# Spreading the late constant setup of the Vector engine (segment flags, expert bias split, expand mask) over the chunk steps of the next-to-last node group

A Trainium2 kernel in raw Bass, reviewed for correctness before it was run.

## The reference

~~~python
import numpy as np
import jax
import jax.numpy as jnp
def _softmax(x, axis=-1):
    return jax.nn.softmax(x, axis=axis)
def _gelu(x):
    return jax.nn.gelu(x, approximate=True)
def _silu(x):
    return jax.nn.silu(x)
def _sigmoid(x):
    return jax.nn.sigmoid(x)
def _layernorm(x, axis=-1, eps=1e-05):
    m = jnp.mean(x, axis=axis, keepdims=True)
    v = jnp.var(x, axis=axis, keepdims=True)
    return (x - m) / jnp.sqrt(v + eps)
def _scatter_add(tgt, idx, src, axis=0):
    return tgt.at[idx].add(src)
def _segment_sum(src, seg, n):
    return jax.ops.segment_sum(src, seg, n)
kernel_name = 'mk_gnn_ffn_d1_gnn_r64_75e456'
def setup_inputs(seed: int=0):
    np.random.seed(seed)
    _w = jnp.asarray
    def _rec_inputs():
        import jax
        import jax.numpy as jnp
        _gk = jax.random.key(seed)
        x = -0.0003019 + 1 * jax.random.normal(jax.random.fold_in(_gk, 1), (10000, 1024), jnp.float32)
        src = jax.random.randint(jax.random.fold_in(_gk, 2), (5000,), 0, 10000, jnp.int32)
        dst = jax.random.randint(jax.random.fold_in(_gk, 3), (5000,), 0, 10000, jnp.int32)
        _o = jnp.argsort(dst, stable=True)
        src = src[_o]
        dst = dst[_o]
        return (x, src, dst)
    x, src, dst = _rec_inputs()
    def _L0_gnn_setup():
        import jax, jax.numpy as jnp
        import numpy as np
        N = 20000
        E = 5000
        IN = 1024
        HID = 256
        H = 4
        D = HID // H
        OUT = 1024
        EPS = 1e-06
        NEG_SLOPE = 0.2
        key = jax.random.key(seed)
        ks = jax.random.split(key, 8)
        x = jax.random.normal(ks[0], (N, IN), dtype=jnp.float32)
        edge_index = jax.random.randint(ks[1], (2, E), 0, N, dtype=jnp.int64)
        s = 0.02
        return {'x': x, 'edge_index': edge_index, 'rms_w': jnp.ones((IN,), dtype=jnp.float32), 'W_down': jax.random.normal(ks[2], (IN, HID), dtype=jnp.float32) * s, 'Wl': jax.random.normal(ks[3], (HID, HID), dtype=jnp.float32) * s, 'Wr': jax.random.normal(ks[4], (HID, HID), dtype=jnp.float32) * s, 'att': jax.random.normal(ks[5], (H, D), dtype=jnp.float32) * s, 'W_up': jax.random.normal(ks[6], (HID, OUT), dtype=jnp.float32) * s}
    _L0_gnn_all = _L0_gnn_setup()
    _L0_gnn_in = {k: v for k, v in _L0_gnn_all.items() if k in ('rms_w', 'W_down', 'Wl', 'Wr', 'att', 'W_up')}
    del _L0_gnn_all
    def _L0_ffn_setup():
        import jax, jax.numpy as jnp
        import numpy as np
        D_MODEL = 1024
        D_HIDDEN = 64
        NUM_EXPERT = 8
        TOP_K = 2
        B, N = (1, 128)
        def _expert_mlp(x, W1, b1, W2, b2, W3, b3):
            h = jax.nn.gelu(jnp.einsum('bnd,dh->bnh', x, W1) + b1, approximate=False)
            h = jax.nn.gelu(jnp.einsum('bnh,hk->bnk', h, W2) + b2, approximate=False)
            return jnp.einsum('bnh,hd->bnd', h, W3) + b3
        key = jax.random.key(seed)
        ks = jax.random.split(key, 8)
        s1 = 1.0 / np.sqrt(D_MODEL)
        s2 = 1.0 / np.sqrt(D_HIDDEN)
        return {'x': jax.random.normal(ks[0], (B, N, D_MODEL), jnp.float32), 'expert_tokens': jax.random.normal(ks[1], (NUM_EXPERT, D_MODEL), jnp.float32), 'W1': jax.random.normal(ks[2], (NUM_EXPERT, D_MODEL, D_HIDDEN), jnp.float32) * s1, 'b1': jnp.zeros((NUM_EXPERT, D_HIDDEN), jnp.float32), 'W2': jax.random.normal(ks[3], (NUM_EXPERT, D_HIDDEN, D_HIDDEN), jnp.float32) * s2, 'b2': jnp.zeros((NUM_EXPERT, D_HIDDEN), jnp.float32), 'W3': jax.random.normal(ks[4], (NUM_EXPERT, D_HIDDEN, D_MODEL), jnp.float32) * s2, 'b3': jnp.zeros((NUM_EXPERT, D_MODEL), jnp.float32)}
    _L0_ffn_all = _L0_ffn_setup()
    _L0_ffn_in = {k: v for k, v in _L0_ffn_all.items() if k in ('expert_tokens', 'W1', 'b1', 'W2', 'b2', 'W3', 'b3')}
    del _L0_ffn_all
    return {'x': x, 'src': src, 'dst': dst, 'L0_gnn_rms_w': _L0_gnn_in['rms_w'], 'L0_gnn_W_down': _L0_gnn_in['W_down'], 'L0_gnn_Wl': _L0_gnn_in['Wl'], 'L0_gnn_Wr': _L0_gnn_in['Wr'], 'L0_gnn_att': _L0_gnn_in['att'], 'L0_gnn_W_up': _L0_gnn_in['W_up'], 'L0_ffn_expert_tokens': _L0_ffn_in['expert_tokens'], 'L0_ffn_W1': _L0_ffn_in['W1'], 'L0_ffn_b1': _L0_ffn_in['b1'], 'L0_ffn_W2': _L0_ffn_in['W2'], 'L0_ffn_b2': _L0_ffn_in['b2'], 'L0_ffn_W3': _L0_ffn_in['W3'], 'L0_ffn_b3': _L0_ffn_in['b3']}
def reference(x, src, dst, L0_gnn_rms_w, L0_gnn_W_down, L0_gnn_Wl, L0_gnn_Wr, L0_gnn_att, L0_gnn_W_up, L0_ffn_expert_tokens, L0_ffn_W1, L0_ffn_b1, L0_ffn_W2, L0_ffn_b2, L0_ffn_W3, L0_ffn_b3):
    import jax
    import jax.numpy as jnp
    def _L0_gnn_ref(x, edge_index, rms_w, W_down, Wl, Wr, att, W_up):
        import jax, jax.numpy as jnp
        import numpy as np
        N = 20000
        E = 5000
        IN = 1024
        HID = 256
        H = 4
        D = HID // H
        OUT = 1024
        EPS = 1e-06
        NEG_SLOPE = 0.2
        n = x.shape[0]
        ms = jnp.mean(jnp.square(x), axis=-1, keepdims=True)
        x = x * jax.lax.rsqrt(ms + EPS) * rms_w
        x = x @ W_down
        loop = jnp.arange(n, dtype=edge_index.dtype)
        src = jnp.concatenate([edge_index[0], loop])
        dst = jnp.concatenate([edge_index[1], loop])
        xl = (x @ Wl).reshape(n, H, D)
        xr = (x @ Wr).reshape(n, H, D)
        msg = xl[src] + xr[dst]
        act = jnp.where(msg > 0, msg, NEG_SLOPE * msg)
        e = jnp.einsum('ehd,hd->eh', act, att)
        m = jax.ops.segment_max(e, dst, num_segments=n)
        p = jnp.exp(e - m[dst])
        denom = jax.ops.segment_sum(p, dst, num_segments=n)
        alpha = p / (denom[dst] + 1e-16)
        out = jax.ops.segment_sum(alpha[..., None] * xl[src], dst, num_segments=n)
        out = out.reshape(n, HID)
        return out @ W_up
    def _L0_ffn_ref(x, expert_tokens, W1, b1, W2, b2, W3, b3):
        import jax, jax.numpy as jnp
        import numpy as np
        D_MODEL = 1024
        D_HIDDEN = 64
        NUM_EXPERT = 8
        TOP_K = 2
        B, N = (1, 128)
        def _expert_mlp(x, W1, b1, W2, b2, W3, b3):
            h = jax.nn.gelu(jnp.einsum('bnd,dh->bnh', x, W1) + b1, approximate=False)
            h = jax.nn.gelu(jnp.einsum('bnh,hk->bnk', h, W2) + b2, approximate=False)
            return jnp.einsum('bnh,hd->bnd', h, W3) + b3
        scores = jnp.einsum('bnd,ed->bne', x, expert_tokens)
        _, topk_idx = jax.lax.top_k(scores, TOP_K)
        outputs = jnp.zeros_like(x)
        num_expert = W1.shape[0]
        for i in range(num_expert):
            w = jnp.mean((topk_idx == i).astype(x.dtype), axis=-1, keepdims=True)
            y = _expert_mlp(x, W1[i], b1[i], W2[i], b2[i], W3[i], b3[i])
            outputs = outputs + y * w
        return outputs
    edge_index = jnp.stack([src, dst])
    x = x + _L0_gnn_ref(_layernorm(x, axis=-1), edge_index, L0_gnn_rms_w, L0_gnn_W_down, L0_gnn_Wl, L0_gnn_Wr, L0_gnn_att, L0_gnn_W_up)
    x = x + _L0_ffn_ref(_layernorm(x, axis=-1)[None], L0_ffn_expert_tokens, L0_ffn_W1, L0_ffn_b1, L0_ffn_W2, L0_ffn_b2, L0_ffn_W3, L0_ffn_b3)[0]
    return x
_drawn_inputs = setup_inputs
def setup_inputs(seed=0):
    import zlib
    import numpy as np
    out = dict(_drawn_inputs(seed))
    spreads = {'L0_gnn_rms_w': (1.0, 0.2),
     'L0_ffn_b1': (0.0, 0.277),
     'L0_ffn_b2': (0.0, 0.1),
     'L0_ffn_b3': (0.0, 0.1)}
    factors = {'L0_gnn_Wr': 46.19, 'L0_gnn_att': 35.706}
    for name, (base, spread) in spreads.items():
        noise = np.random.default_rng([zlib.crc32(name.encode()), seed]).standard_normal(out[name].shape)
        drawn = base * np.exp(spread * noise) if base else spread * noise
        out[name] = jnp.asarray(drawn.astype(out[name].dtype))
    for name, factor in factors.items():
        out[name] = (out[name] * factor).astype(out[name].dtype)
    return out
~~~

## The kernel before

This version passed the check below.

Parts that the change does not touch are left out, as marked.

~~~python
from contextlib import ExitStack
import concourse.bass as bass
from concourse import mybir
N, D = 10000, 1024
E = 5000
HID, H = 256, 4
HD = HID // H
NE, EH = 8, 64
P, J = 125, 4
G = P * J
NG = N // G
KD = D // 128
KH = HID // 128
MF = NE * EH // 128
HALF = 512
NC = E // P
CG = 2
NBG = NC // CG
TD = 4
CB = 4
NB = NC // CB
SPLIT = 112
LN_EPS, RMS_EPS = 1e-5, 1e-6
SLOPE = 0.2
TABLE = N + E // 2
CPG = NC // NG
MAPW = 100
HV = HID + H
FAR = -1.0e38
F32, F32R, BF16, I32 = mybir.dt.float32, mybir.dt.float32r, mybir.dt.bfloat16, mybir.dt.int32
ALU = mybir.AluOpType
ACT = mybir.ActivationFunctionType
AX = mybir.AxisListType
# ... lines 34 to 37 left out
def build(nc, x, src, dst, rms_w, w_down, wl, wr, att, w_up, tok, w1, b1, w2, b2, w3, b3, out):
    ctx = ExitStack()
    with ctx:
        base = [(nc.sbuf_base + 31) // 32 * 32]
        origin = base[0]
        def put(name, shape, dt, at):
            return nc.alloc_sbuf_tensor_at(name, shape, dt, offset=origin + at)
        def run_of(at, *items):
            made = []
            for name, shape, dt in items:
# ... lines 48 to 53 left out
        def sem(name):
            return ctx.enter_context(nc.semaphore(name))
        psum = ctx.enter_context(nc.psum_tensor("psum", [128, 8 * HALF], F32))
        bank = [psum[:, HALF * i:HALF * (i + 1)] for i in range(8)]
        table = nc.dram_tensor("node_table", [TABLE, 2 * HID], F32)
        where_from = nc.dram_tensor("where_from", [N + P, 1], I32)
# ... lines 60 to 96 left out
        wlr_raw = put("wlr_raw", [128, KH, 2 * HID], F32, a_end - KH * 2 * HID * 4)
        (idx_rows, idx_f, tok_rows, b3_raw, b3_hi, b3_lo, expand_raw, own_rows, _) = run_of(
            at1,
            ("idx_rows", [2 * NC, 3, P + 1], I32), ("idx_f", [2 * NC, 3, P + 1], F32), ("tok_rows", [NE, D], F32),
            ("b3_raw", [2 * NE, D], F32), ("b3_hi", [2 * NE, D], F32R), ("b3_lo", [2 * NE, D], F32),
            ("expand_raw", [NE, NE * EH], F32), ("own_rows", [MAPW, N // MAPW], I32))
        xls, xld, dst_row, at4 = run_of(
            at2, ("xls", [P + 1, NC, HV], F32), ("xld", [P, NC, HID], F32), ("dst_row", [P + 1, E], I32))
        td, msg, at5 = run_of(
            at4, ("td", [P, TD, CG, 2 * HID], F32), ("msg", [P, 2, 2, CG, HID], F32))
        zmat, b_end = run_of(at5, ("zmat", [P, NC, NC], F32))
        max_t, seg, tips, tip_row, carried, carried_t, _ = run_of(
            at4, ("max_t", [2 * NC, 2, P], F32), ("seg", [2 * NC, 2, 2, P], F32), ("tips", [2 * NC, 2, 2], F32),
            ("tip_row", [H, 3, 2 * NC], F32), ("carried", [H, 2, 2 * NC + 1], F32), ("carried_t", [2 * NC, 2, H], F32))
        (smat, orow, tot, rden, lsb, carry, _) = run_of(
            at4,
            ("smat", [P + 1, 2, CB, P], F32), ("orow", [P, 2, CB, HID], F32), ("tot", [P, CB, H], F32),
            ("rden", [P, CB, H], F32), ("lsb", [NC, HV], F32), ("carry", [NC, HV], F32))
        (cx1, cxn, cxt_hi, cxt_lo, gl, h_hi, h_lo, agg, aggt_hi, aggt_lo, sc_t, w_t, score, beats, beats2, rank,
         wdup, c_end) = run_of(
            at3,
            ("cx1", [P, J, D], F32), ("cxn", [P, J, D], F32),
            ("cxt_hi", [128, 2, G], F32R), ("cxt_lo", [128, 2, G], F32R), ("gl", [128, MF, G], F32),
            ("h_hi", [128, MF, G], F32R), ("h_lo", [128, MF, G], F32R), ("agg", [P, J, HID], F32),
            ("aggt_hi", [128, KH, G], F32R), ("aggt_lo", [128, KH, G], F32R),
            ("sc_t", [128, G], F32), ("w_t", [2 * NE, G], F32R), ("score", [P, J, NE], F32),
            ("beats", [P, J, NE, NE], F32), ("beats2", [P, J, NE, NE], F32), ("rank", [P, J, NE], F32),
            ("wdup", [P, J, 2, NE], F32))
        at_cx0 = (nc.sbuf_usable_end - origin - J * D * 4) // 32 * 32
        cx = [put("cx0", [P, J, D], F32, at_cx0), cx1]
        assert c_end <= at_cx0
        assert origin + max(a_end, b_end, c_end, at3) <= nc.sbuf_usable_end, (a_end, b_end, c_end)
        consts = sem("consts")
        raw_idx, raw_small, raw_wa, raw_wlr, raw_wc = (
            sem("raw_idx"), sem("raw_small"), sem("raw_wa"), sem("raw_wlr"), sem("raw_wc"))
        raw_dst_row, raw_w3 = sem("raw_dst_row"), sem("raw_w3")
        setup_v, setup_t, setup_s, setup_p = sem("setup_v"), sem("setup_t"), sem("setup_s"), sem("setup_p")
        first_loaded = [sem(f"first_loaded{j}") for j in range(J)]
        ax_loaded = [sem("ax_loaded0"), sem("ax_loaded1")]
        a_bn, a_aggr, a_var, a_rstd, a_nb = sem("a_bn"), sem("a_aggr"), sem("a_var"), sem("a_rstd"), sem("a_nb")
        a_xn, a_tp, a_hi, a_lo, a_mm = sem("a_xn"), sem("a_tp"), sem("a_hi"), sem("a_lo"), sem("a_mm")
        a_hhi, a_hlo, a_lr = sem("a_hhi"), sem("a_hlo"), sem("a_lr")
        a_ev_s, a_ev_v = sem("a_ev_s"), sem("a_ev_v")
        t_stored = [sem("t_stored0"), sem("t_stored1")]
        gathered = [sem(f"gathered{t}") for t in range(TD)]
        b_split_s, b_split_v = sem("b_split_s"), sem("b_split_v")
        b_xld, b_leak, b_mul, b_red = sem("b_xld"), sem("b_leak"), sem("b_mul"), sem("b_red")
        b_max, b_max_t, b_seg, b_tip, b_carried, b_back, b_exp = (
            sem("b_max"), sem("b_max_t"), sem("b_seg"), sem("b_tip"), sem("b_carried"), sem("b_back"), sem("b_exp"))
        b_zsel, b_v, b_z, b_l, b_lsb = sem("b_zsel"), sem("b_v"), sem("b_z"), sem("b_l"), sem("b_lsb")
        b_sb, b_num, b_den, b_self, b_out = sem("b_sb"), sem("b_num"), sem("b_den"), sem("b_self"), sem("b_out")
        h_aggr, h_var, h_rstd, h_nb = sem("h_aggr"), sem("h_var"), sem("h_rstd"), sem("h_nb")
        wd_split, b_flags = sem("wd_split"), sem("b_flags")
        b_sum, b_slope = sem("b_sum"), sem("b_slope")
        b_mask, carry_put, w1_split_p = sem("b_mask"), sem("carry_put"), sem("w1_split_p")
        map_copied, map_put, map_loaded = sem("map_copied"), sem("map_put"), sem("map_loaded")
        rows_stored = [sem("rows_stored0"), sem("rows_stored1")]
        cx_loaded = [[sem(f"cx_loaded{par}_{j}") for j in range(J)] for par in range(2)]
        out_stored = [[sem(f"out_stored{par}_{j}") for j in range(J)] for par in range(2)]
        agg_loaded = sem("agg_loaded")
        c_tp, c_mm, c_atp, c_up, c_rs, c_w2, c_wtp, c_wx, c_w3 = (
            sem("c_tp"), sem("c_mm"), sem("c_atp"), sem("c_up"), sem("c_rs"), sem("c_w2"), sem("c_wtp"),
            sem("c_wx"), sem("c_w3"))
        c_hi, c_ahi, c_g1, c_h1hi, c_g2, c_h2hi, c_xn = (
            sem("c_hi"), sem("c_ahi"), sem("c_g1"), sem("c_h1hi"), sem("c_g2"), sem("c_h2hi"), sem("c_xn"))
        c_lo, c_alo, c_sc, c_h1lo, c_upv, c_w3v, c_rt, c_w, c_wt, c_wmul, c_h2lo = (
            sem("c_lo"), sem("c_alo"), sem("c_sc"), sem("c_h1lo"), sem("c_upv"), sem("c_w3v"), sem("c_rt"),
            sem("c_w"), sem("c_wt"), sem("c_wmul"), sem("c_h2lo"))
        c_h1lo_p = sem("c_h1lo_p")
        c_bn, c_aggr, c_var, c_rstd, c_nb = sem("c_bn"), sem("c_aggr"), sem("c_var"), sem("c_rstd"), sem("c_nb")
        turns, turns_p = sem("turns"), sem("turns_p")
        w3_split_s, w3_split_v = sem("w3_split_s"), sem("w3_split_v")
        x_g = x.rearrange("(g p j) d -> g p (j d)", p=P, j=J)
        out_g = out.rearrange("(g p j) d -> g p (j d)", p=P, j=J)
        t_g = table[0:N, :].rearrange("(g p j) d -> g p (j d)", p=P, j=J)
        t_half = table[:, :].rearrange("n (a d) -> (n a) d", a=2)
        t_edge = t_half[2 * N:2 * N + E, :].rearrange("(c p) d -> p c d", p=P)
        T_A, H_A, X_A = bank[0:4], bank[4:6], bank[6:8]
        ACC, T_C, Y = bank[0:4], bank[4:6], bank[6:8]
        UP_BANK = [Y[1]] * 5 + [Y[0], Y[1], Y[0]]
        DOWN_BANK = [ACC[0], ACC[1], Y[1], Y[0], ACC[2], ACC[3], Y[0], Y[1]]
        W2P = MF + 1
        KU = 4
        WEIGHTING = [(0, slice(0, G // 2)), (0, slice(G // 2, G))] + [(m, slice(0, G)) for m in range(1, MF)]
        def messages(par):
            return psum[0:P, 2 * CG * HID * par:2 * CG * HID * (par + 1)].rearrange(
                "p (k c d) -> p k c d", k=2, c=CG)
        def batches_of_gathers(engine, body):
# ... lines 185 to 189 left out
        FILL = 2 * CG * 16
        def wait_gathered(engine, b, t):
            wait(engine, gathered[t], FILL // TD * (b - t) + FILL)
        block = ctx.enter_context(nc.Block())
        def pairs(engine, body, last=NG):
            for par in range(2):
                body(par, par)
# ... lines 197 to 206 left out
        def _(sp):
# ... lines 208 to 220 left out
            sp.dma_start(wlr_raw[:, :, HID:], wr.rearrange("(k p) n -> p k n", p=128)).then_inc(raw_wlr, 16)
            sp.wait_ge(consts, 1)
            sp.dma_start(idx_rows[0:NC, 0, 0:P], src.rearrange("(c p) -> c p", p=P)).then_inc(raw_idx, 16)
            for r in (0, NC):
# ... lines 225 to 232 left out
            sp.dma_start(tok_rows[:, :], tok).then_inc(raw_small, 16)
            sp.dma_start(b3_raw[0:NE, :], b3).then_inc(raw_small, 16)
            sp.dma_start(b3_raw[NE:2 * NE, :], b3).then_inc(raw_small, 16)
            sp.dma_start(att_bc[:, :], att.rearrange("h d -> (h d)").partition_broadcast(P)).then_inc(raw_small, 16)
            sp.dma_start(b1c[:, :], b1.rearrange("(m a) h -> (a h) m", a=2),
# ... lines 238 to 245 left out
            sp.dma_start(from_idx[:, :, :],
                         where_from[0:N, :].rearrange("(g p j) a -> p g (j a)", p=P, j=J)).then_inc(map_loaded, 16)
            sp.wait_ge(setup_v, 13)
            sp.wait_ge(consts, 3)
            sp.dma_start(wup_raw[:, :, :], w_up.rearrange("(k p) n -> p k n", p=128)).then_inc(raw_wc, 16)
            for k in range(KD):
                sp.dma_start(w1_raw[:, k, :].rearrange("p (e h) -> p e h", e=NE),
                             w1[:, 128 * k:128 * (k + 1), :].rearrange("e p h -> p e h")).then_inc(raw_wc, 16)
            for par in range(2):
                sp.wait_ge(t_stored[par], 32 * (NG // 2))
            sp.wait_ge(b_xld, NBG)
            sp.dma_start(dst_row[:, :], dst.partition_broadcast(P + 1)).then_inc(raw_dst_row, 16)
# ... lines 258 to 274 left out
            for j in range(J):
                load_cx(1, 1, j)
            sp.wait_ge(consts, 4)
            w2_pairs = w2.rearrange("(m a) h k -> a h m k", a=2)
            for a in range(2):
# ... lines 280 to 295 left out
            for par in range(2):
                for j in range(J):
                    sp.wait_ge(out_stored[par][j], 16 * NG)
        @block.gpsimd
        def _(pool):
            pool.memset(idx_rows[:, :, :], -1)
            pool.memset(tok_st[:, :, :].bitcast(F32), 0.0)
            pool.memset(ident[:, :], 0.0).then_inc(consts, 1)
            pool.wait_ge(consts, 1)
            pool.affine_select(out=ident[:, :], in_=ident[:, :], compare_op=ALU.not_equal, fill=1.0, base=0,
                               pattern=[[-1, 128]], channel_multiplier=1).then_inc(consts, 1)
            pool.memset(neg_half[:, :], -0.5).then_inc(setup_p, 1)
            pool.memset(expand_raw[:, :], 1.0)
# ... lines 309 to 324 left out
            pool.affine_select(out=expand_raw[:, :], in_=expand_raw[:, :], compare_op=ALU.is_ge, fill=0.0,
                               base=EH - 1, pattern=[[-1, NE * EH]], channel_multiplier=EH).then_inc(consts, 1)
            pool.dma_start(where_from[0:N, :].rearrange("(p i) a -> p (i a)", p=MAPW), own_rows[:, :]
                           ).then_inc(map_put, 16)
# ... lines 329 to 331 left out
            def body(g, par):
                if has(g, 2):
                    rstd_a(g + 2, par)
                if isinstance(g, int) and g == 0:
                    pool.wait_ge(setup_v, 9)
                pool.wait_ge(map_put, 16 * (CPG * g + 1))
                pool.sem_inc(turns_p, 1)
# ... lines 339 to 342 left out
                for q in range(CPG):
                    pool.wait_ge(map_put, 16 * (CPG * g + q + 1))
                    pool.sem_inc(turns_p, 1)
                    pool.indirect_dma_start(
                        out=where_from[:, :], out_offset=bass.IndirectOffsetOnAxis(ap=idx_now[:, q:q + 1], axis=0),
                        in_=row_now[:, q:q + 1], in_offset=None).then_inc(map_put, 16)
            rstd_a(0, 0)
            rstd_a(1, 1)
            pairs(pool, body)
            for par in range(2):
                pool.wait_ge(t_stored[par], 32 * (NG // 2))
            pool.wait_ge(setup_v, 9)
            for b in range(NBG):
                t = b % TD
# ... lines 357 to 370 left out
            for n, (lo, raw, hi) in enumerate(((wup_lo, wup_raw, wup_hi), (w1_lo, w1_raw, w1_hi))):
                pool.wait_ge(b_split_s, n + 1)
                pool.tensor_tensor(lo[:, :, :], raw[:, :, :], hi[:, :, :].bitcast(F32), ALU.subtract
                                   ).then_inc(w1_split_p, 1)
            pool.wait_ge(b_exp, 1)
            with pool.Fori(0, NB) as b:
                rows = xld[:, bass.ds(CB * b, CB), :].rearrange("p c (h d) -> p c h d", h=H)
                pool.tensor_tensor(rows, rows,
                                   pexp[:, 1, :, bass.ds(CB * b, CB)].rearrange("p h c -> p c h").unsqueeze(3)
                                   .broadcast_to([P, CB, H, HD]), ALU.mult).then_inc(b_self, 1)
            pool.wait_ge(b_out, NB)
            pool.memset(w2_raw[:, :, :], 0.0).then_inc(consts, 1)
            def gather_rows(g):
                pool.tensor_copy(idx_now[:, :], from_idx[:, bass.ds(g, 1), :].rearrange("p g j -> p (g j)")
                                 ).then_inc(map_copied, 1)
                pool.wait_ge(map_copied, NG + 1 + g)
                pool.sem_inc(turns_p, 1)
                for j in range(J):
# ... lines 389 to 406 left out
            def body_c(g, par):
# ... lines 408 to 411 left out
                for m in range(1, MF):
                    pool.wait_ge(c_h1hi, MF * g + m + 1)
                    pool.tensor_tensor(h_lo[:, m, :], gl[:, m, :], h_hi[:, m, :].bitcast(F32),
                                       ALU.subtract).then_inc(c_h1lo_p, 1)
                if has(g, 1):
                    rstd_c(g + 1, 1 - par)
            pairs(pool, body_c)
        @block.scalar
        def _(act):
# ... lines 421 to 471 left out
            act.wait_ge(raw_wc, 16 * (1 + KD))
            act.activation(wup_hi[:, :, :], wup_raw[:, :, :], ACT.Copy).then_inc(b_split_s, 1)
            act.activation(w1_hi[:, :, :], w1_raw[:, :, :], ACT.Copy).then_inc(b_split_s, 1)
            def body_b(b, t):
                wait_gathered(act, b, t)
# ... lines 477 to 545 left out
        def _(dve):
# ... lines 547 to 559 left out
            def bias_of(g, par, rstd_sem, nb_sem):
                dve.wait_ge(rstd_sem, g + 1)
                dve.scalar_tensor_tensor(nbias[:, par, :], mv[:, par, :, 0], -1.0, rstd[:, par, :],
                                         ALU.mult, ALU.mult).then_inc(nb_sem, 1)
            def moments_a(g, par):
                moments(g, par, a_bn, a_aggr, a_var, 1.0 + RMS_EPS, LN_EPS * RMS_EPS)
# ... lines 566 to 577 left out
            def low(g, k):
                dve.wait_ge(a_hi, KD * g + k + 1)
                dve.tensor_tensor(axt_lo[:, k % 4, :], T_A[k % 4][:, 0:G], axt_hi[:, k % 4, :].bitcast(F32),
                                  ALU.subtract).then_inc(a_lo, 1)
            dve.wait_ge(raw_wa, 16 * 2)
            for k in range(KD):
                dve.tensor_scalar(wd_hi[:, k, :], wd_raw[:, k, :], rmsw[:, k:k + 1], None, ALU.mult
                                  ).then_inc(wd_split, 1)
            for k in range(KD):
                dve.wait_ge(wd_split, k + 1)
                last = dve.scalar_tensor_tensor(wd_lo[:, k, :], wd_raw[:, k, :], rmsw[:, k:k + 1],
                                                wd_hi[:, k, :].bitcast(F32), ALU.mult, ALU.subtract)
            last.then_inc(setup_v, 1)
            low(0, 0)
            low(0, 1)
            def indices_setup():
                dve.wait_ge(setup_t, 1)
                dve.tensor_scalar(src_idx[:, :], X_A[0][0:P, 0:NC], 2.0, None, ALU.mult)
                dve.tensor_copy(dst_idx[:, :], X_A[0][0:P, NC:2 * NC])
                dve.tensor_copy(dst_col[:, :], X_A[0][0:P + 1, NC:2 * NC])
                dve.tensor_copy(dst_next_col[:, :], X_A[0][0:P, 2 * NC:3 * NC]).then_inc(setup_v, 1)
                dve.tensor_copy(last_of_chunk[:, :], idx_f[0:NC, 1, P - 1:P])
                dve.tensor_tensor(flags[:, 0, 1:P], idx_f[:, 1, 1:P], idx_f[:, 1, 0:P - 1], ALU.not_equal)
                dve.tensor_tensor(flags[:, 0, 0:1], idx_f[:, 1, 0:1], idx_f[:, 1, P:P + 1], ALU.not_equal)
                dve.tensor_tensor(flags[:, 1, :], idx_f[:, 1, 0:P], idx_f[:, 2, 0:P], ALU.not_equal)
                dve.wait_ge(setup_p, 2)
                dve.tensor_copy(trash[:, :], scat_idx[:, 0:1]).then_inc(setup_v, 1)
                dve.wait_ge(setup_v, 5)
                dve.tensor_scalar(flags[:, :, :], flags[:, :, :], FAR, None, ALU.mult)
                dve.tensor_tensor(dst_next_col[:, :], dst_next_col[:, :], dst_col[0:P, :],
                                  ALU.is_equal).then_inc(setup_v, 1)
                dve.tensor_scalar(eq_last[:, :], dst_col[0:P, :], -1.0, trash[:, 0:1], ALU.mult, ALU.add
                                  ).then_inc(setup_v, 1)
                dve.wait_ge(setup_v, 7)
                dve.tensor_tensor(dst_next_col[:, :], dst_next_col[:, :], eq_last[:, :],
                                  ALU.mult).then_inc(setup_v, 1)
                dve.wait_ge(setup_v, 8)
                dve.tensor_tensor(scat_idx[:, :], dst_col[0:P, :], dst_next_col[:, :], ALU.add
                                  ).then_inc(setup_v, 1)
            def experts_setup():
                dve.wait_ge(setup_t, 2)
                tok_t = X_A[1][:, 0:KD * NE].rearrange("p (k e) -> p k e", e=NE)
                dve.tensor_copy(tok_st[:, :, 0:NE], tok_t).then_inc(setup_v, 1)
                dve.wait_ge(setup_v, 10)
                dve.tensor_tensor(tok_st[:, :, NE:2 * NE], tok_t, tok_st[:, :, 0:NE].bitcast(F32), ALU.subtract
                                  ).then_inc(setup_v, 1)
            def bias_setup():
                dve.tensor_tensor_scan(through[:, 0, :], flags[:, 0, :], flags[:, 0, :], 0.0, ALU.min, ALU.min)
                dve.tensor_tensor_scan(through[:, 1, ::-1], flags[:, 1, ::-1], flags[:, 1, ::-1], 0.0, ALU.min,
                                       ALU.min).then_inc(b_flags, 1)
                dve.wait_ge(b_flags, 1)
                for way, at in ((0, P - 1), (1, 0)):
                    dve.tensor_copy(chunk_flags[:, way, :], through[:, way, at:at + 1].broadcast_to([2 * NC, H])
                                    ).then_inc(b_flags, 1)
                dve.tensor_copy(b3_hi[:, :], b3_raw[:, :])
                dve.tensor_scalar(dup_rest[:, :], dup_mask[:, :], -1.0, 1.0, ALU.mult, ALU.add)
                dve.wait_ge(consts, 3)
                dve.tensor_copy(expand[:, :], expand_raw[:, :]).then_inc(setup_v, 1)
                dve.wait_ge(setup_v, 12)
                dve.tensor_tensor(b3_lo[:, :], b3_raw[:, :], b3_hi[:, :].bitcast(F32), ALU.subtract
                                  ).then_inc(b_split_v, 1)
                dve.wait_ge(b_split_v, 1)
                dve.tensor_scalar(b3_lo[:, :], b3_lo[:, :], dup_rest[:, 0:1], None, ALU.mult).then_inc(b_split_v, 1)
                dve.wait_ge(b_split_v, 2)
                dve.scalar_tensor_tensor(b3_hl[:, :], b3_hi[:, :].bitcast(F32), dup_mask[:, 0:1], b3_lo[:, :],
                                         ALU.mult, ALU.add).then_inc(setup_v, 1)
            def empty_lr(g, par, j):
                dve.wait_ge(a_lr, J * g + j + 1)
                wait(dve, t_stored[par], 16 * (g - par))
                dve.tensor_copy(trow[:, par, 2 * HID * j:2 * HID * (j + 1)], X_A[1][0:P, :]).then_inc(a_ev_v, 1)
            def body(g, par):
                at_start = isinstance(g, int) and g == 0
                for k in range(2, KD):
                    low(g, k)
                    if at_start:
                        if k == 2:
                            for piece in range(8):
                                bn_a(1, 1, piece)
                            moments_a(1, 1)
                        elif k == 3:
                            bias_of(1, 1, a_rstd, a_nb)
                        elif k == 4:
                            dve.wait_ge(setup_s, 1)
                            dve.tensor_tensor(wlr_lo[:, :, :], wlr_raw[:, :, :], wlr_hi[:, :, :].bitcast(F32),
                                              ALU.subtract).then_inc(setup_v, 1)
                        else:
                            for piece in range(3 * (k - 5), min(3 * (k - 4), 8)):
                                bn_a(2, 0, piece)
                    elif has(g, 2):
                        bn_a(g + 2, par, k - 2)
                        if k >= 6:
                            bn_a(g + 2, par, k)
                if at_start:
                    dve.wait_ge(raw_idx, 16 * 9)
                    dve.tensor_copy(idx_f[:, :, :], idx_rows[:, :, :]).then_inc(setup_v, 1)
                for m in range(KH):
                    dve.wait_ge(a_hhi, KH * g + m + 1)
                    dve.tensor_tensor(ht_lo[:, par, m, :], H_A[m][:, 0:G],
                                      ht_hi[:, par, m, :].bitcast(F32), ALU.subtract).then_inc(a_hlo, 1)
                if has(g, 1):
                    low(g + 1, 0)
                if has(g, -1):
                    empty_lr(g - 1, 1 - par, 1)
                if has(g, 2):
                    moments_a(g + 2, par)
                if has(g, 1):
                    low(g + 1, 1)
                if has(g, 2):
                    bias_of(g + 2, par, a_rstd, a_nb)
                if has(g, -1):
                    empty_lr(g - 1, 1 - par, 3)
                if at_start:
                    dve.wait_ge(raw_small, 16 * 6)
                    indices_setup()
                    experts_setup()
                if isinstance(g, int) and g == NG - 2:
                    bias_setup()
            pairs(dve, body)
            empty_lr(NG - 1, 1, 1)
            empty_lr(NG - 1, 1, 3)
            def sum_scores(b, t):
                par = t % 2
                dve.wait_ge(b_slope, b + 1)
                dve.tensor_tensor(msg[:, par, :, :, :], messages(par), msg[:, par, :, :, :], ALU.max
                                  ).then_inc(b_leak, 1)
                dve.wait_ge(b_leak, b + 1)
                rows = msg[:, par, :, :, :].rearrange("p k c d -> p (k c) d")
                dve.tensor_tensor(rows, rows, att_bc[:, :].unsqueeze(1).broadcast_to([P, 2 * CG, HID]),
                                  ALU.mult).then_inc(b_mul, 1)
                dve.wait_ge(b_mul, b + 1)
                for kind in range(2):
                    dve.tensor_reduce(
                        pe_pair[:, kind, :, bass.ds(CG * b, CG)].rearrange("p h c -> p c h"),
                        msg[:, par, kind, :, :].rearrange("p c (h d) -> p c h d", h=H),
                        AX.X, ALU.add).then_inc(b_red, 1)
            batches_of_gathers(dve, sum_scores)
            dve.wait_ge(b_red, 2 * NBG)
            dve.tensor_tensor(pexp[:, 0, :, :], pe_pair[:, 0, :, :], pe_pair[:, 1, :, :], ALU.max
                              ).then_inc(b_max, 1)
            dve.wait_ge(b_xld, NBG)
            for q in range(2):
                dve.wait_ge(b_max_t, q + 1)
                dve.tensor_copy(max_t[:, q, :], bank[q][0:2 * NC, 0:P]).then_inc(b_max, 1)
            for q in range(2):
                dve.wait_ge(b_max, q + 2)
                dve.tensor_tensor_scan(seg[:, 0, q, :], flags[:, 0, :], max_t[:, q, :], FAR, ALU.add, ALU.max
                                       ).then_inc(b_seg, 1)
                dve.tensor_tensor_scan(seg[:, 1, q, ::-1], flags[:, 1, ::-1], max_t[:, q, ::-1], FAR, ALU.add,
                                       ALU.max).then_inc(b_seg, 1)
            dve.wait_ge(b_seg, 4)
            dve.tensor_copy(tips[:, 0, :], seg[:, 0, :, P - 1])
            dve.tensor_copy(tips[:, 1, :], seg[:, 1, :, 0]).then_inc(b_tip, 1)
            dve.memset(carried[:, 0, 0:1], FAR)
            dve.memset(carried[:, 1, 2 * NC:2 * NC + 1], FAR)
            dve.wait_ge(b_max_t, 3)
            dve.tensor_copy(tip_row[:, :, :], bank[2][0:H, 0:3 * 2 * NC].rearrange("p (a c) -> p a c", a=3)
                            ).then_inc(b_tip, 1)
            dve.wait_ge(b_tip, 2)
            dve.tensor_tensor_scan(carried[:, 0, 1:2 * NC + 1], tip_row[:, 1, :], tip_row[:, 0, :], FAR,
                                   ALU.add, ALU.max)
            dve.tensor_tensor_scan(carried[:, 1, 0:2 * NC][:, ::-1], tip_row[:, 2, ::-1], tip_row[:, 0, ::-1], FAR,
                                   ALU.add, ALU.max).then_inc(b_tip, 1)
            dve.wait_ge(b_max_t, 4)
            dve.tensor_copy(carried_t[:, :, :], bank[3][0:2 * NC, 0:2 * H].rearrange("p (a r) -> p a r", a=2)
                            ).then_inc(b_carried, 1)
            dve.wait_ge(b_carried, 1)
            for way in range(2):
                for q in range(2):
                    dve.scalar_tensor_tensor(seg[:, way, q, :], through[:, way, :],
                                             carried_t[:, way, 2 * way + q:2 * way + q + 1], seg[:, way, q, :],
                                             ALU.add, ALU.max).then_inc(b_carried, 1)
            dve.wait_ge(b_carried, 5)
            dve.tensor_tensor(max_t[:, :, :], seg[:, 0, :, :], seg[:, 1, :, :], ALU.max).then_inc(b_carried, 1)
# ... lines 751 to 753 left out
            dve.scalar_tensor_tensor(earlier[:, 1:NC], dst_row[0:NC, P - 1:E - P:P], last_of_chunk[:, 0:1],
                                     earlier[:, 1:NC], ALU.is_equal, ALU.mult).then_inc(b_mask, 1)
            dve.wait_ge(b_zsel, 1)
            dve.wait_ge(b_mask, 1)
            dve.tensor_copy(zmat[:, :, :].rearrange("p a b -> p (a b)")[:, 0:NC * NC:NC + 1], eq_last[:, :]
                            ).then_inc(b_mask, 1)
            for kind in range(2):
                dve.wait_ge(b_back, 2)
                dve.tensor_tensor(pe_pair[:, kind, :, :], pe_pair[:, kind, :, :],
                                  bank[2][0:P, 0:H * NC].rearrange("p (h c) -> p h c", h=H),
                                  ALU.subtract).then_inc(b_max, 1)
            dve.wait_ge(b_exp, 1)
            dve.tensor_copy(xls[0:P, :, HID:HV], pexp[:, 0, :, :].rearrange("p h c -> p c h"))
            def weigh(b, par):
                rows = xls[0:P, bass.ds(CB * b, CB), 0:HID].rearrange("p c (h d) -> p c h d", h=H)
                dve.tensor_tensor(rows, rows,
                                  pexp[:, 0, :, bass.ds(CB * b, CB)].rearrange("p h c -> p c h").unsqueeze(3)
                                  .broadcast_to([P, CB, H, HD]), ALU.mult).then_inc(b_v, 1)
            with dve.Fori(0, NB // 2) as i:
                for par in range(2):
# ... lines 774 to 813 left out
            def low_agg(m, g):
                dve.wait_ge(c_ahi, KH * g + m + 1)
                dve.tensor_tensor(aggt_lo[:, m, :], T_C[m][:, 0:G], aggt_hi[:, m, :].bitcast(F32),
                                  ALU.subtract).then_inc(c_alo, 1)
            def low_x(g, k):
                dve.wait_ge(c_hi, KD * g + k + 1)
                dve.tensor_tensor(cxt_lo[:, k % 2, :], T_C[k % 2][:, 0:G], cxt_hi[:, k % 2, :].bitcast(F32),
                                  ALU.subtract).then_inc(c_lo, 1)
            def residual(g, par, u, y):
                j, n = u // 2, u % 2
# ... lines 824 to 826 left out
                piece = cx[par][:, j, HALF * n:HALF * (n + 1)]
                dve.tensor_tensor(piece, piece, y[0:P, :], ALU.add).then_inc(c_upv, 1)
            def bn_c(g, par, u):
                if u == 0:
# ... lines 831 to 835 left out
            def low1(g, m):
                dve.wait_ge(c_h1hi, MF * g + m + 1)
                dve.tensor_tensor(h_lo[:, m, :], gl[:, m, :], h_hi[:, m, :].bitcast(F32),
                                  ALU.subtract).then_inc(c_h1lo, 1)
            def low2(g, step):
                m, rows = WEIGHTING[step]
                dve.wait_ge(c_h2hi, W2P * g + step + 1)
                dve.tensor_tensor(h_lo[:, m, rows], gl[:, m, rows], h_hi[:, m, rows].bitcast(F32),
                                  ALU.subtract).then_inc(c_h2lo, 1)
            def weight(g, step):
                m, rows = WEIGHTING[step]
# ... lines 847 to 850 left out
            def route(g):
# ... lines 852 to 854 left out
                dve.wait_ge(c_rt, 5 * g + 1)
                dve.tensor_tensor(score[:, :, :], score[:, :, :], parts[:, :, NE:2 * NE], ALU.add).then_inc(c_rt, 1)
                dve.wait_ge(c_rt, 5 * g + 2)
                other = score[:, :, :].unsqueeze(2).broadcast_to([P, J, NE, NE])
# ... lines 859 to 868 left out
                dve.wait_ge(c_rt, 5 * g + 5)
                dve.tensor_reduce(rank[:, :, :], beats[:, :, :, :], AX.X, ALU.add).then_inc(c_w, 1)
                dve.wait_ge(c_w, 3 * g + 1)
                for a in range(2):
# ... lines 873 to 878 left out
            def result(g, par, u):
                j, n = u // 2, u % 2
                dve.wait_ge(c_w3, 8 * g + u + 1)
                piece = cx[par][:, j, HALF * n:HALF * (n + 1)]
                dve.tensor_tensor(piece, piece, DOWN_BANK[u][0:P, :], ALU.add).then_inc(c_w3v, 1)
            def body_c(g, par):
                nxt, npar, more = g + 1, 1 - par, has(g, 1)
# ... lines 886 to 891 left out
                for k in range(2, KD):
# ... lines 893 to 896 left out
                    if isinstance(g, int) and g == 0:
                        if k == 2:
                            dve.wait_ge(w3_split_s, 1)
                            dve.tensor_tensor(w2_lo[:, :, :], w2_raw[:, :, :], w2_hi[:, :, :].bitcast(F32),
                                              ALU.subtract).then_inc(w3_split_v, 1)
                        elif k < 3 + MF:
                            m = k - 3
                            dve.wait_ge(w3_split_s, m + 2)
                            dve.tensor_tensor(w3_lo[:, m, :], w3_raw[:, m, :], w3_hi[:, m, :].bitcast(F32),
                                              ALU.subtract).then_inc(w3_split_v, 1)
                dve.wait_ge(c_mm, KD * (g + 1))
                wait(dve, c_rs, g)
# ... lines 909 to 943 left out
            def first_bias(tiles, rstd_sem, nb_sem):
                dve.wait_ge(rstd_sem, 1)
                dve.scalar_tensor_tensor(nbias[:, 0, tiles], mv[:, 0, tiles, 0], -1.0, rstd[:, 0, tiles],
                                         ALU.mult, ALU.mult).then_inc(nb_sem, 1)
            for m in range(KH):
                low_agg(m, 0)
# ... lines 950 to 970 left out
        def _(pe):
# ... lines 972 to 975 left out
            def small_setup():
                pe.wait_ge(setup_v, 3)
                for n in range(3):
                    last = pe.transpose(X_A[0][0:P + 1, NC * n:NC * (n + 1)], idx_f[0:NC, n, :], ident[0:NC, 0:NC])
# ... lines 980 to 994 left out
            def left_right(g, par, j):
                if j == 0:
                    pe.wait_ge(a_hlo, KH * (g + 1))
                    if isinstance(g, int) and g == 0:
                        pe.wait_ge(setup_v, 11)
                wait(pe, a_ev_s if j % 2 == 0 else a_ev_v, 2 * g + j // 2)
                for m in range(KH):
# ... lines 1002 to 1005 left out
            def body(g, par):
# ... lines 1007 to 1022 left out
                if isinstance(g, int) and g == 0:
                    small_setup()
            pe.wait_ge(consts, 2)
            turn(0, 0, 0)
            turn(0, 0, 1)
            pe.wait_ge(setup_v, 1)
            pairs(pe, body)
            for j in range(J):
# ... lines 1031 to 1042 left out
            for q in range(2):
                pe.transpose(bank[q][0:2 * NC, 0:P], pexp[:, 0, 2 * q:2 * q + 2, :].rearrange("p h c -> p (h c)"),
                             ident[0:P, 0:P]).then_inc(b_max_t, 1)
            pe.wait_ge(b_flags, 3)
            pe.wait_ge(b_tip, 1)
            for n, columns in enumerate((tips[:, :, :].rearrange("p a q -> p (a q)"), chunk_flags[:, 0, :],
# ... lines 1049 to 1234 left out
_INS = ["x", "src", "dst", "L0_gnn_rms_w", "L0_gnn_W_down", "L0_gnn_Wl", "L0_gnn_Wr", "L0_gnn_att", "L0_gnn_W_up",
        "L0_ffn_expert_tokens", "L0_ffn_W1", "L0_ffn_b1", "L0_ffn_W2", "L0_ffn_b2", "L0_ffn_W3", "L0_ffn_b3"]
def kernel(**inputs):
# ... lines 1238 to 1242 left out
    for name in _INS:
        a = np.ascontiguousarray(inputs[name])
        arrays[f"in_{name}"] = a
        args.append(nc.dram_tensor(f"in_{name}", a.shape, mybir.dt.from_np(a.dtype), kind="ExternalInput").ap())
    args.append(nc.dram_tensor("out_0", (N, D), F32, kind="ExternalOutput").ap())
# ... lines 1248 to 1251 left out
~~~

## The change

The one-off Vector work that prepares the running segment flags, the `b3` high/low split and the `expand` matrix used to run as one block at the end of the body for group `NG - 2`. The new `late_setup(k)` cuts it into five pieces issued after `low(g, k)` for k = 3 to 7 of that group. Those steps have no batch-norm statistics left to compute, so the semaphore round trips between the pieces are covered by useful work. The semaphore of the bias split is renamed `b3_split`, since only that split uses it.

~~~diff
--- before.py
+++ after.py
@@ -138,9 +138,9 @@
         a_hhi, a_hlo, a_lr = sem("a_hhi"), sem("a_hlo"), sem("a_lr")
         a_ev_s, a_ev_v = sem("a_ev_s"), sem("a_ev_v")
         t_stored = [sem("t_stored0"), sem("t_stored1")]
         gathered = [sem(f"gathered{t}") for t in range(TD)]
-        b_split_s, b_split_v = sem("b_split_s"), sem("b_split_v")
+        b_split_s, b3_split = sem("b_split_s"), sem("b3_split")
         b_xld, b_leak, b_mul, b_red = sem("b_xld"), sem("b_leak"), sem("b_mul"), sem("b_red")
         b_max, b_max_t, b_seg, b_tip, b_carried, b_back, b_exp = (
             sem("b_max"), sem("b_max_t"), sem("b_seg"), sem("b_tip"), sem("b_carried"), sem("b_back"), sem("b_exp"))
         b_zsel, b_v, b_z, b_l, b_lsb = sem("b_zsel"), sem("b_v"), sem("b_z"), sem("b_l"), sem("b_lsb")
@@ -620,28 +620,34 @@
                 dve.tensor_copy(tok_st[:, :, 0:NE], tok_t).then_inc(setup_v, 1)
                 dve.wait_ge(setup_v, 10)
                 dve.tensor_tensor(tok_st[:, :, NE:2 * NE], tok_t, tok_st[:, :, 0:NE].bitcast(F32), ALU.subtract
                                   ).then_inc(setup_v, 1)
-            def bias_setup():
-                dve.tensor_tensor_scan(through[:, 0, :], flags[:, 0, :], flags[:, 0, :], 0.0, ALU.min, ALU.min)
-                dve.tensor_tensor_scan(through[:, 1, ::-1], flags[:, 1, ::-1], flags[:, 1, ::-1], 0.0, ALU.min,
-                                       ALU.min).then_inc(b_flags, 1)
-                dve.wait_ge(b_flags, 1)
-                for way, at in ((0, P - 1), (1, 0)):
-                    dve.tensor_copy(chunk_flags[:, way, :], through[:, way, at:at + 1].broadcast_to([2 * NC, H])
-                                    ).then_inc(b_flags, 1)
-                dve.tensor_copy(b3_hi[:, :], b3_raw[:, :])
-                dve.tensor_scalar(dup_rest[:, :], dup_mask[:, :], -1.0, 1.0, ALU.mult, ALU.add)
-                dve.wait_ge(consts, 3)
-                dve.tensor_copy(expand[:, :], expand_raw[:, :]).then_inc(setup_v, 1)
-                dve.wait_ge(setup_v, 12)
-                dve.tensor_tensor(b3_lo[:, :], b3_raw[:, :], b3_hi[:, :].bitcast(F32), ALU.subtract
-                                  ).then_inc(b_split_v, 1)
-                dve.wait_ge(b_split_v, 1)
-                dve.tensor_scalar(b3_lo[:, :], b3_lo[:, :], dup_rest[:, 0:1], None, ALU.mult).then_inc(b_split_v, 1)
-                dve.wait_ge(b_split_v, 2)
-                dve.scalar_tensor_tensor(b3_hl[:, :], b3_hi[:, :].bitcast(F32), dup_mask[:, 0:1], b3_lo[:, :],
-                                         ALU.mult, ALU.add).then_inc(setup_v, 1)
+            def late_setup(k):
+                if k == 3:
+                    dve.tensor_tensor_scan(through[:, 0, :], flags[:, 0, :], flags[:, 0, :], 0.0, ALU.min, ALU.min)
+                    dve.tensor_tensor_scan(through[:, 1, ::-1], flags[:, 1, ::-1], flags[:, 1, ::-1], 0.0,
+                                           ALU.min, ALU.min).then_inc(b_flags, 1)
+                    dve.wait_ge(b_flags, 1)
+                    for way, at in ((0, P - 1), (1, 0)):
+                        dve.tensor_copy(chunk_flags[:, way, :], through[:, way, at:at + 1].broadcast_to([2 * NC, H])
+                                        ).then_inc(b_flags, 1)
+                elif k == 4:
+                    dve.tensor_copy(b3_hi[:, :], b3_raw[:, :])
+                    dve.tensor_scalar(dup_rest[:, :], dup_mask[:, :], -1.0, 1.0, ALU.mult, ALU.add)
+                    dve.wait_ge(consts, 3)
+                    dve.tensor_copy(expand[:, :], expand_raw[:, :]).then_inc(setup_v, 1)
+                elif k == 5:
+                    dve.wait_ge(setup_v, 12)
+                    dve.tensor_tensor(b3_lo[:, :], b3_raw[:, :], b3_hi[:, :].bitcast(F32), ALU.subtract
+                                      ).then_inc(b3_split, 1)
+                elif k == 6:
+                    dve.wait_ge(b3_split, 1)
+                    dve.tensor_scalar(b3_lo[:, :], b3_lo[:, :], dup_rest[:, 0:1], None, ALU.mult
+                                      ).then_inc(b3_split, 1)
+                elif k == 7:
+                    dve.wait_ge(b3_split, 2)
+                    dve.scalar_tensor_tensor(b3_hl[:, :], b3_hi[:, :].bitcast(F32), dup_mask[:, 0:1],
+                                             b3_lo[:, :], ALU.mult, ALU.add).then_inc(setup_v, 1)
             def empty_lr(g, par, j):
                 dve.wait_ge(a_lr, J * g + j + 1)
                 wait(dve, t_stored[par], 16 * (g - par))
                 dve.tensor_copy(trow[:, par, 2 * HID * j:2 * HID * (j + 1)], X_A[1][0:P, :]).then_inc(a_ev_v, 1)
@@ -662,8 +668,10 @@
                                               ALU.subtract).then_inc(setup_v, 1)
                         else:
                             for piece in range(3 * (k - 5), min(3 * (k - 4), 8)):
                                 bn_a(2, 0, piece)
+                    elif isinstance(g, int) and g == NG - 2:
+                        late_setup(k)
                     elif has(g, 2):
                         bn_a(g + 2, par, k - 2)
                         if k >= 6:
                             bn_a(g + 2, par, k)
@@ -689,10 +697,8 @@
                 if at_start:
                     dve.wait_ge(raw_small, 16 * 6)
                     indices_setup()
                     experts_setup()
-                if isinstance(g, int) and g == NG - 2:
-                    bias_setup()
             pairs(dve, body)
             empty_lr(NG - 1, 1, 1)
             empty_lr(NG - 1, 1, 3)
             def sum_scores(b, t):
~~~

## The check

The check is the build for the chip, then a run in the instruction-level simulator with its race detector on. The run must end, and the outputs must be finite and agree with the reference within bounds. The ways it can end:

A. it passes
B. a data race: two accesses to the same memory (SBUF, PSUM or DRAM) that nothing orders, a PSUM bank conflict among them
C. a semaphore race: a wait that different increments can meet, or an increment or clear that is not ordered with a wait and can change what the wait sees
D. deadlock or hang: instructions wait on each other for ever, whether the build finds the cycle, the simulator stops, or the run times out
E. NaN or inf turns up in an output or on the way
F. wrong values: finite, but they differ from the reference by more than the check allows
G. a read of memory that was never written or still holds another tile's data, or an access out of bounds
H. the build refuses the kernel: no space, an operand or instruction that the hardware rules do not allow, or a check of the builder such as low-precision accumulation
I. the chip stops the program with an error

## The review, before the run

**Is every piece issued, exactly once?** KD = 1024 // 128 = 8, so `for k in range(2, KD)` gives k = 2..7. The pieces sit at 3, 4, 5, 6 and 7, and k = 2 does nothing. NG = 20. The guard `isinstance(g, int) and g == NG - 2` is the one the old call used, and the old version depended on it firing once to reach `setup_v` 13. Group 18 is not `at_start`, so the new `elif` is reached.

**Does the new `elif` swallow work?** It stands before `elif has(g, 2)`. For g = 18 that branch would be `bn_a(20, ...)`, a group that does not exist, so nothing is lost. Groups 0, 1, 19 and the looped groups take their old branches.

**`setup_v` counts, all on Vector.**
- `wd_lo` makes 1, `wlr_lo` 2 and `idx_f` 3.
- `indices_setup` makes 4 to 9, and `experts_setup` makes 10 and 11.
- `expand` at k = 4 makes 12, and `b3_hl` at k = 7 makes 13.
- `dve.wait_ge(setup_v, 12)` at k = 5 and `sp.wait_ge(setup_v, 13)` are therefore met by the same instructions as before.

**`b3_split` and `b_flags`.** `b3_split` gets 1 at k = 5, waited at k = 6, and 2 at k = 6, waited at k = 7. `b_flags` gets 1 from the second scan, then 2 and 3 from the two `chunk_flags` copies. The tensor queue's `pe.wait_ge(b_flags, 3)` still holds.

**Same-engine dependencies.** The Trainium skill's VectorE page warns that a Vector read after a Vector write needs a semaphore.
- `b3_hi` and `dup_rest` are written before the `expand` copy that raises `setup_v` to 12, and are read after that wait.
- `b3_lo` is rewritten after `b3_split` 1 and read after 2.
- `through` is read after `b_flags` 1.
- The interleaved `low` touches only `axt_lo`, `axt_hi` and `T_A`.

**Inputs.** `b3_raw` landed under `dve.wait_ge(raw_small, 16 * 6)` in group 0. `flags` was finished in group 0 behind later `setup_v` waits. `expand_raw` is covered by `consts` 3, waited in the k = 4 piece.

**Deadlock.** The new waits in the k loop are on Vector's own earlier increments, plus `consts` 3. Pool raises `consts` 3 before its group loop. No wait reaches forward to PE, ACT or SP work of group 18.

**Earlier release of the SP queue.** This place deserves the least trust. `setup_v` 13 now fires after `low(18, 7)`, not after `low(19, 1)` and `empty_lr(17, 1, 3)`. The loads of `wup_raw` and `w1_raw` may start that much sooner. Their placement is left out.
- They need 8 KiB + 16 KiB = 24 KiB per partition. The setup run at `at1` (`idx_rows` to `own_rows`) takes about 21.4 KiB, which suggests that they reuse it.
- The last readers there on Vector are `expand` (12) and `b3_hl` (13).
- The PE transposes of `idx_f` and `tok_rows` are ordered through `setup_t`, which Vector waited in group 0. `own_rows` feeds only the first `map_put` transfer, long before the map is read back.
- Most group buffers are still used by group 19 after the old release point, so an overlap with them would already have raced.
- The narrow exception is a buffer whose last use lies between the two points. Nothing visible puts the raw weights there.

**Rename.** The visible uses of `b_split_v` are all in the rewritten block. A use in an omitted line would stop the build with a name error. The weight splits use `b_split_s` and `w1_split_p`, so a leftover is unlikely.

**Numerics.** The operations, operands and their order are unchanged, and no PSUM bank is newly used.

Chances: A 93%, B 3%, C 0.5%, D 1%, E 0.3%, F 0.5%, G 0.4%, H 1%, I 0.3%.

Forecast: A

## The result

The version passed the check.

## Which parts matter

Each of these was run through the same check:

- the change without its part at lines 666 to 666 (from `elif has(g, 2):`) of the kernel before: deadlocked ("DeadlockException: Deadlock detected! / simulate(): machine quiescent with 40 timeline(s) still parked — deadlock: /   core 0 I-1700: parked on SemWait { wait: SyncWait { sync_type: semaphore, id: 105, ant_name: Some("raw_wc"), wait_mode: sem_ge_imm, wait_value: Some(144), wait_reg: None }, receive_overhead_ns: 8 }")

## Why

The change moves existing instructions to new points in the Vector queue. It keeps every operation, operand and semaphore step, renaming only `b_split_v` to `b3_split`. So the questions are whether each piece is issued, whether its waits can be met there, and what the earlier release of other queues allows.

**Every piece must be issued.** In the printed code `late_setup(k)` is now the only source of the 12th and 13th `setup_v` increments and of the three `b_flags` increments.
- KD = 1024 // 128 = 8, so `for k in range(2, KD)` gives k = 2 to 7. The pieces keyed 3 to 7 all exist, and k = 2 matches none of them.
- The guard `isinstance(g, int) and g == NG - 2` selects group 18.

The run with a part left out decides how much hangs on this. Without the call in the k loop, and with the old `bias_setup()` call also gone, the kernel deadlocked. The tool names a wait for `raw_wc` to reach 144.
- The count fits: `act.wait_ge(raw_wc, 16 * (1 + KD))` is 16 * 9 = 144, from one `wup_raw` load and eight `w1_raw` loads.
- In code order those loads stand on the SP queue behind `sp.wait_ge(setup_v, 13)`.
- The Vector increments number 11 once `experts_setup` is done. The 12th is the `expand` copy at k = 4 and the 13th is `b3_hl` at k = 7.
- With neither issued, SP stops at 13 and the nine loads never start, so the reader of `raw_wc` waits for ever. `pe.wait_ge(b_flags, 3)` would be unmet too. The tool reports 40 parked timelines but prints only one.

A key of `k == 8` on the last piece would have left the count at 12 and stopped SP at the same wait (not run).

**No wait looks ahead.** On the Vector queue each self-wait stands after its increment.
- `dve.wait_ge(setup_v, 12)` at k = 5 follows the `expand` copy at k = 4.
- `dve.wait_ge(b3_split, 1)` at k = 6 follows the subtraction at k = 5, and the wait for 2 at k = 7 follows the multiply at k = 6.
- Exchanging pieces 5 and 6 would put the wait for `b3_split` 1 in front of both increments of that semaphore, which stand in the same queue, and hang Vector (not run).
- The one foreign wait, `dve.wait_ge(consts, 3)`, is met by Pool's `expand_raw` select, which stands before Pool's group loop.

**Same-engine reads.** `b3_hi` and `dup_rest` carry no increment of their own, but they precede the `expand` copy, whose increment guards their readers. `through` is guarded by `b_flags` 1. The interleaved `low(g, k)` works on `axt_lo`, `axt_hi` and `T_A`, none of which the pieces use.

**No work is swallowed.** The new branch precedes `elif has(g, 2)`. For group 18 that branch would serve group 20, and NG is 20.

**Earlier release of the loads.** `setup_v` 13 now comes after `low(18, 7)`, before the rest of group 18's Vector body, so SP may load `wup_raw` and `w1_raw` sooner. The pass with the race detector on found no conflict with whatever those bytes held. It does not show which line gives the order, since the placement is not printed.

The evidence also does not settle whether the change saves time, and no run tested an individual wait inside the pieces.

## On a chip

The simulator pass does not show that Vector's self-waits suffice on silicon; the Trainium skill's VectorE page reports stale Vector reads directly after a Vector write, removed in its measured cases by a semaphore, one intervening Vector op or forced strict ordering, and the code has a wait between the write and the read of each value that the moved pieces both write and read. Whether the interleaving shortens the run on a chip rests on nothing shown.

## The review in hindsight

The forecast was right. The deciding step was the count under "`setup_v` counts, all on Vector": "`expand` at k = 4 makes 12, and `b3_hl` at k = 7 makes 13", together with the check that k runs from 2 to 7 so that each piece is issued. The run without the call in the k loop confirms that this is what the change depends on: the kernel then deadlocks with `raw_wc` short of 144, the loads that stand behind `sp.wait_ge(setup_v, 13)`.

The review put its least trust in the earlier start of the `wup_raw` and `w1_raw` loads. It said that their placement was not visible and that the overlap with the setup tiles was only suggested by sizes. The pass shows no race there, but does not confirm that guess about the layout. The fear about a leftover use of `b_split_v` is closed by the pass, since the kernel built.

## What to carry to other kernels

When a block of one-off setup is cut into pieces keyed by a loop index, check that every key lies in the loop's range and that the guarding branch is reached, because a piece that is never issued takes its increments with it. Follow each increment to its last waiter: here the missing call on Vector showed up as a deadlock on a load semaphore two queues away. Check also that each piece's self-wait still stands after its increment in the queue, and what an earlier final increment lets other queues start.
